# PSUM placement of the score-bound product and the theta-phi product in a fused attention and non-local block with seven-product matmuls

A Trainium2 kernel in Tile, reviewed for correctness before it was run.

## The reference

~~~python
import numpy as np
import jax
import jax.numpy as jnp
def _softmax(x, axis=-1):
    return jax.nn.softmax(x, axis=axis)
def _gelu(x):
    return jax.nn.gelu(x, approximate=True)
def _silu(x):
    return jax.nn.silu(x)
def _sigmoid(x):
    return jax.nn.sigmoid(x)
def _layernorm(x, axis=-1, eps=1e-5):
    m = jnp.mean(x, axis=axis, keepdims=True)
    v = jnp.var(x, axis=axis, keepdims=True)
    return (x - m) / jnp.sqrt(v + eps)
def _scatter_add(tgt, idx, src, axis=0):
    return tgt.at[idx].add(src)
def _segment_sum(src, seg, n):
    return jax.ops.segment_sum(src, seg, n)
kernel_name = 'mk_conv_seq_d2_conv_nchw512_272ffc'
def setup_inputs(seed: int = 0):
    np.random.seed(seed)
    _w = jnp.asarray
    def _rec_inputs():
        import jax
        import jax.numpy as jnp
        _gk = jax.random.key(seed)
        x = -0.0002928 + 1 * jax.random.normal(jax.random.fold_in(_gk, 1), (8, 512, 32, 32), jnp.float32)
        return x
    x = _rec_inputs()
    def _L0_conv_setup():
        import jax, jax.numpy as jnp
        import numpy as np
        HEADS = 8
        def _conv1x1(x, W, b):
            return jnp.einsum('bchw,oc->bohw', x, W) + b[None, :, None, None]
        key = jax.random.key(seed)
        ks = jax.random.split(key, 9)
        B, C, H, W = (8, 512, 32, 32)
        s = 0.02
        return {'x': jax.random.normal(ks[0], (B, C, H, W), dtype=jnp.float32), 'Wq': jax.random.normal(ks[1], (C, C), dtype=jnp.float32) * s, 'bq': jax.random.normal(ks[2], (C,), dtype=jnp.float32) * s, 'Wk': jax.random.normal(ks[3], (C, C), dtype=jnp.float32) * s, 'bk': jax.random.normal(ks[4], (C,), dtype=jnp.float32) * s, 'Wv': jax.random.normal(ks[5], (C, C), dtype=jnp.float32) * s, 'bv': jax.random.normal(ks[6], (C,), dtype=jnp.float32) * s, 'Wp': jax.random.normal(ks[7], (C, C), dtype=jnp.float32) * s, 'bp': jax.random.normal(ks[8], (C,), dtype=jnp.float32) * s}
    _L0_conv_all = _L0_conv_setup()
    _L0_conv_in = {k: v for k, v in _L0_conv_all.items() if k in ('Wq', 'bq', 'Wk', 'bk', 'Wv', 'bv', 'Wp', 'bp', )}
    del _L0_conv_all
    def _L1_conv_setup():
        import jax, jax.numpy as jnp
        import numpy as np
        B, C, H, W_DIM = (32, 512, 56, 56)
        C_INTER = C // 2
        EPS = 1e-05
        def _conv1x1(x, w, b):
            return jnp.einsum('bchw,oc->bohw', x, w) + b[None, :, None, None]
        key = jax.random.key(seed)
        ks = jax.random.split(key, 5)
        s_in = 1.0 / np.sqrt(C)
        s_mid = 1.0 / np.sqrt(C_INTER)
        return {'x': jax.random.normal(ks[0], (B, C, H, W_DIM), dtype=jnp.float32), 'g_w': jax.random.normal(ks[1], (C_INTER, C), dtype=jnp.float32) * s_in, 'g_b': jnp.zeros((C_INTER,), dtype=jnp.float32), 'theta_w': jax.random.normal(ks[2], (C_INTER, C), dtype=jnp.float32) * s_in, 'theta_b': jnp.zeros((C_INTER,), dtype=jnp.float32), 'phi_w': jax.random.normal(ks[3], (C_INTER, C), dtype=jnp.float32) * s_in, 'phi_b': jnp.zeros((C_INTER,), dtype=jnp.float32), 'W_w': jax.random.normal(ks[4], (C, C_INTER), dtype=jnp.float32) * s_mid, 'W_b': jnp.zeros((C,), dtype=jnp.float32), 'gamma': jnp.ones((C,), dtype=jnp.float32), 'beta': jnp.zeros((C,), dtype=jnp.float32)}
    _L1_conv_all = _L1_conv_setup()
    _L1_conv_in = {k: v for k, v in _L1_conv_all.items() if k in ('g_w', 'g_b', 'theta_w', 'theta_b', 'phi_w', 'phi_b', 'W_w', 'W_b', 'gamma', 'beta', )}
    del _L1_conv_all
    return {
        "x": x,
        "L0_conv_Wq": _L0_conv_in["Wq"],
        "L0_conv_bq": _L0_conv_in["bq"],
        "L0_conv_Wk": _L0_conv_in["Wk"],
        "L0_conv_bk": _L0_conv_in["bk"],
        "L0_conv_Wv": _L0_conv_in["Wv"],
        "L0_conv_bv": _L0_conv_in["bv"],
        "L0_conv_Wp": _L0_conv_in["Wp"],
        "L0_conv_bp": _L0_conv_in["bp"],
        "L1_conv_g_w": _L1_conv_in["g_w"],
        "L1_conv_g_b": _L1_conv_in["g_b"],
        "L1_conv_theta_w": _L1_conv_in["theta_w"],
        "L1_conv_theta_b": _L1_conv_in["theta_b"],
        "L1_conv_phi_w": _L1_conv_in["phi_w"],
        "L1_conv_phi_b": _L1_conv_in["phi_b"],
        "L1_conv_W_w": _L1_conv_in["W_w"],
        "L1_conv_W_b": _L1_conv_in["W_b"],
        "L1_conv_gamma": _L1_conv_in["gamma"],
        "L1_conv_beta": _L1_conv_in["beta"],
    }
def reference(x, L0_conv_Wq, L0_conv_bq, L0_conv_Wk, L0_conv_bk, L0_conv_Wv, L0_conv_bv, L0_conv_Wp, L0_conv_bp, L1_conv_g_w, L1_conv_g_b, L1_conv_theta_w, L1_conv_theta_b, L1_conv_phi_w, L1_conv_phi_b, L1_conv_W_w, L1_conv_W_b, L1_conv_gamma, L1_conv_beta):
    import jax
    import jax.numpy as jnp
    def _L0_conv_ref(x, Wq, bq, Wk, bk, Wv, bv, Wp, bp):
        import jax, jax.numpy as jnp
        import numpy as np
        HEADS = 8
        def _conv1x1(x, W, b):
            return jnp.einsum('bchw,oc->bohw', x, W) + b[None, :, None, None]
        B, C, H, W = x.shape
        h = HEADS
        d = C // h
        scale = jnp.asarray(d, x.dtype) ** (-0.5)
        q = _conv1x1(x, Wq, bq).reshape(B, h, d, H * W)
        k = _conv1x1(x, Wk, bk).reshape(B, h, d, H * W)
        v = _conv1x1(x, Wv, bv).reshape(B, h, d, H * W)
        attn = jax.nn.softmax(jnp.einsum('bhdn,bhdm->bhnm', q, k) * scale, axis=-1)
        out = jnp.einsum('bhnm,bhdm->bhdn', attn, v).reshape(B, C, H, W)
        return x + _conv1x1(out, Wp, bp)
    def _L1_conv_ref(x, g_w, g_b, theta_w, theta_b, phi_w, phi_b, W_w, W_b, gamma, beta):
        import jax, jax.numpy as jnp
        import numpy as np
        B, C, H, W_DIM = (32, 512, 56, 56)
        C_INTER = C // 2
        EPS = 1e-05
        def _conv1x1(x, w, b):
            return jnp.einsum('bchw,oc->bohw', x, w) + b[None, :, None, None]
        b, c, h, w = x.shape
        n = h * w
        g_x = _conv1x1(x, g_w, g_b).reshape(b, C_INTER, n)
        theta_x = _conv1x1(x, theta_w, theta_b).reshape(b, C_INTER, n)
        phi_x = _conv1x1(x, phi_w, phi_b).reshape(b, C_INTER, n)
        f_div_C = jnp.einsum('bcn,bdn->bcd', theta_x, phi_x) / n
        y = jnp.einsum('bcd,bdn->bcn', f_div_C, g_x).reshape(b, C_INTER, h, w)
        z = _conv1x1(y, W_w, W_b) + x
        mean = jnp.mean(z, axis=(0, 2, 3), keepdims=True)
        var = jnp.var(z, axis=(0, 2, 3), keepdims=True)
        z_hat = (z - mean) * jax.lax.rsqrt(var + EPS)
        return z_hat * gamma[None, :, None, None] + beta[None, :, None, None]
    def _gn(v, G=32, eps=1e-5):
        B_, C_, H_, W_ = v.shape
        g = v.reshape(B_, G, C_ // G, H_, W_)
        m = jnp.mean(g, axis=(2, 3, 4), keepdims=True)
        s = jnp.var(g, axis=(2, 3, 4), keepdims=True)
        return ((g - m) / jnp.sqrt(s + eps)).reshape(v.shape)
    def _ln_c(v, eps=1e-6):
        m = jnp.mean(v, axis=1, keepdims=True)
        s = jnp.var(v, axis=1, keepdims=True)
        return (v - m) / jnp.sqrt(s + eps)
    def _ln_t(v, eps=1e-5):
        m = jnp.mean(v, axis=-1, keepdims=True)
        s = jnp.var(v, axis=-1, keepdims=True)
        return (v - m) / jnp.sqrt(s + eps)
    def _to_tokens(v):
        B_, C_, H_, W_ = v.shape
        return v.reshape(B_, C_, H_ * W_).transpose(0, 2, 1)
    def _from_tokens(t, like):
        B_, C_, H_, W_ = like.shape
        return t.transpose(0, 2, 1).reshape(B_, C_, H_, W_)
    x = _L0_conv_ref(x, L0_conv_Wq, L0_conv_bq, L0_conv_Wk, L0_conv_bk, L0_conv_Wv, L0_conv_bv, L0_conv_Wp, L0_conv_bp)
    x = _L1_conv_ref(x, L1_conv_g_w, L1_conv_g_b, L1_conv_theta_w, L1_conv_theta_b, L1_conv_phi_w, L1_conv_phi_b, L1_conv_W_w, L1_conv_W_b, L1_conv_gamma, L1_conv_beta)
    return x
~~~

## The kernel before

This version deadlocked:

~~~text
DeadlockException: Deadlock detected!
Tile x_2_1412 (needed by I-1413, InstDMACopy from kernel.py::63) is waiting for a slot of tag 'x' of pool 'xp' (bufs=2); all of that tag's slots are held by x_0_96, x_1_341.
Tile w_WqT_2_1228 (needed by I-1229, InstDMACopy from kernel.py::86) is waiting for a slot of tag 'w' of pool 'wr' (bufs=3); all of that tag's slots are held by w_WgT_0_1134, w_WpT_0_979, w_tp_0_1074.
Tile bound_1_1186 (needed by I-1187, InstMatmult from kernel.py::199) is waiting for a slot of tag 's0' of pool 'psS' (bufs=1); all of that tag's slots are held by pp_0_0_1178.
If the tiles on a line above must be live at the same time, raise bufs= for their tag or give some of them another tag.
  line 601, in kernel: with tile.TileContext(nc) as tc:
~~~

~~~python
from contextlib import ExitStack
import concourse.bass as bass
import concourse.tile as tile
from concourse import mybir
from concourse.masks import make_identity
from concourse._compat import with_exitstack
F32 = mybir.dt.float32
I32 = mybir.dt.int32
AF = mybir.ActivationFunctionType
ALU = mybir.AluOpType
AX = mybir.AxisListType
PSUM = bass.MemoryType.PSUM
DRAM = bass.MemoryType.DRAM
P = 128
HEADS = 8
EPS = 1e-5
BOUND = 60.0
def attention_nonlocal_kernel(tc: tile.TileContext, a: dict, out: bass.AP):
    sound = unshifted(tc, a, out)
    with tc.If(sound < P):
        shifted(tc, a, out)
@with_exitstack
def unshifted(ctx: ExitStack, tc: tile.TileContext, a: dict, out: bass.AP):
    nc = tc.nc
    B, C, H, W = a["x"].shape
    N = H * W
    CC = C // P
    NB = N // P
    NH = N // 512
    D = C // HEADS
    SCALE = float(D) ** -0.5
    NPAIR = HEADS // 2
    CI = a["WgT"].shape[1]
    IC = CI // P
    KEEP = 2
    RUN = 4
    LEAD = 128
    const = ctx.enter_context(tc.tile_pool(name="const", bufs=1))
    small = ctx.enter_context(tc.tile_pool(name="small", bufs=4))
    xp = ctx.enter_context(tc.tile_pool(name="xp", bufs=2))
    mats = ctx.enter_context(tc.tile_pool(name="mats", bufs=1))
    wr = ctx.enter_context(tc.tile_pool(name="wr", bufs=3))
    w2 = ctx.enter_context(tc.tile_pool(name="w2", bufs=2))
    ring = ctx.enter_context(tc.tile_pool(name="ring", bufs=12))
    psS = ctx.enter_context(tc.tile_pool(name="psS", bufs=1, space=PSUM))
    psO = ctx.enter_context(tc.tile_pool(name="psO", bufs=2, space=PSUM))
    dram = ctx.enter_context(tc.tile_pool(name="dram", bufs=1, space=DRAM))
    x_v = a["x"].rearrange("b (cc p) h w -> b p cc (h w)", p=P)
    out_v = out.rearrange("b (cc p) h w -> b p cc (h w)", p=P)
    def pe(ins):
        tc.keep_in_program_order(ins)
    free = ["s0", "s1", "s2"]
    def bank(tag, name):
        return psS.tile([P, 2, 512], F32, tag=tag, name=name)
    def next_bank(name):
        free.append(free.pop(0))
        return bank(free[-1], name)
    def block(name):
        return ring.tile([P, 2, 512], F32, tag="e", name=name)
    def load_x(b):
        t = xp.tile([P, CC, N], F32, tag="x", name=f"x_{b}")
        for cc in range(CC):
            nc.sync.dma_start(t[:, cc, :], x_v[b, :, cc, :])
        return t
    def load_col(name):
        t = const.tile(list(a[name].shape), F32, tag=name, name=name)
        nc.scalar.dma_start(t, a[name])
        return t
    turned = {n: a[n].rearrange("(c p) f -> p c f", p=P) for n in ("WqT", "WvT", "WkT", "WpT", "WgT")}
    theta, phi = (a[n].rearrange("(c p) f -> p c f", p=P) for n in ("WthetaT", "WphiT"))
    kept, corner = {}, {}
    def quarter(name, m, k):
        ks = slice(k * CC // 2, (k + 1) * CC // 2)
        if name == "tp":
            return (theta, phi)[m][:, ks, :]
        half = turned[name].shape[2] // 2
        return turned[name][:, ks, m * half:(m + 1) * half]
    def weight_sums(w, a21, eng):
        for to, l, r, op in ((3, a21, w[:, 2], ALU.add), (4, w[:, 3], w[:, 0], ALU.subtract),
                             (5, w[:, 0], a21, ALU.subtract), (6, w[:, 1], w[:, 4], ALU.subtract)):
            eng.tensor_tensor(w[:, to], l, r, op)
    def load_w(name, b, dma, eng):
        half = quarter(name, 0, 0).shape[2]
        w = wr.tile([P, 7, 2, half], F32, tag="w", name=f"w_{name}_{b}")
        if b:
            dma.dma_start(w, kept[name])
            return w
        a21 = block(f"a21_{name}")[:, :, :half]
        for to, m, k in ((w[:, 0], 0, 0), (w[:, 1], 0, 1), (w[:, 2], 1, 1), (a21, 1, 0)):
            dma.dma_start(to, quarter(name, m, k))
        weight_sums(w, a21, eng)
        kept[name] = dram.tile([P, 7, 2, half], F32, tag=f"kept_{name}", name=f"kept_{name}")
        dma.dma_start(kept[name], w)
        corner[name] = a21
        return w
    def join_bias(w):
        for oc in range(CC):
            m, mc = divmod(oc, CC // 2)
            ps = next_bank(f"pbp_{oc}")
            for c in range(CC):
                k, kc = divmod(c, CC // 2)
                quarter = {(0, 0): w[:, 0], (0, 1): w[:, 1], (1, 0): corner["WpT"], (1, 1): w[:, 2]}[m, k]
                pe(nc.tensor.matmul(ps[:, 0, :1], quarter[:, kc, mc * P:(mc + 1) * P], bv[:, c:c + 1],
                                    start=(c == 0), stop=(c == CC - 1)))
            nc.vector.tensor_tensor(bp[:, oc:oc + 1], bp[:, oc:oc + 1], ps[:, 0, :1], ALU.add)
    def data_sums(quarters, name, width=2):
        b11, b12, b21, b22 = quarters
        t = [block(f"t{i}_{name}")[:, :width, :] for i in range(4)]
        nc.vector.tensor_tensor(t[0], b12, b11, ALU.subtract)
        nc.vector.tensor_tensor(t[1], b22, t[0], ALU.subtract)
        nc.vector.tensor_tensor(t[2], b22, b12, ALU.subtract)
        nc.vector.tensor_tensor(t[3], b21, t[1], ALU.subtract)
        return {"11": b11, "21": b21, "22": b22, "t1": t[0], "t2": t[1], "t3": t[2], "t4": t[3]}
    def quarters_of(t):
        return [t[:, k * CC // 2:(k + 1) * CC // 2, h * 512:(h + 1) * 512] for k in range(2) for h in range(NH)]
    SEVEN = (("11", 0, "11", 0, "11", True), ("s1t1", 3, "t1", 1, "22", True), ("s2t2", 4, "t2", 0, "12", True),
             ("s4", 6, "22", 1, "12", False), ("s3t3", 5, "t3", 0, "22", False), ("12", 1, "21", 2, "11", False),
             ("t4", 2, "t4", 0, "21", True))
    def seven(name, w, data, positions_out, first, add, between=None):
        nk, half = w.shape[2], w.shape[3]
        tags = list(free)
        slots, begun = {}, set()
        for n, (what, wi, di, s, to, is_first) in enumerate(SEVEN):
            if s not in slots:
                slots[s] = bank(tags[s], f"{name}_{s}")
            ps, d = slots[s], data[di]
            if positions_out:
                parts = [(ps.rearrange("p h (i f) -> p (h i) f", f=half)[:, i, :], i * half // 512,
                          lambda k, i=i: d[:, k, i * P:(i + 1) * P], lambda k: w[:, wi, k, :])
                         for i in range(512 // P)]
            else:
                parts = [(ps[:, m, :], m, lambda k, m=m: w[:, wi, k, m * P:(m + 1) * P], lambda k: d[:, k, :])
                         for m in range(half // P)]
            for to_ps, at, lhsT, rhs in parts:
                for k in range(nk):
                    pe(nc.tensor.matmul(to_ps, lhsT(k), rhs(k), start=(s, at) not in begun, stop=(k == nk - 1),
                                        skip_group_check=True))
                    begun.add((s, at))
            (first if is_first else add)(to, ps)
            if between and n in between:
                between[n]()
        free[:] = [tags[1], tags[2], tags[0]]
    def rows(q):
        return slice((int(q[0]) - 1) * CC // 2, int(q[0]) * CC // 2)
    def cols(q):
        return slice((int(q[1]) - 1) * 512, int(q[1]) * 512)
    def add_to(t):
        def add(q, ps):
            at = t[:, rows(q), cols(q)]
            nc.vector.tensor_tensor(at, at, ps, ALU.add)
        return add
    w = {"q": load_w("WqT", 0, nc.scalar, nc.vector)}
    xt = load_x(0)
    w["v"] = load_w("WvT", 0, nc.scalar, nc.gpsimd)
    w["k"] = load_w("WkT", 0, nc.scalar, nc.gpsimd)
    bq, bk, bv, bp, gb, wb = (load_col(n) for n in ("bq", "bk", "bvc", "bp", "gb", "Wb"))
    gamma, beta = load_col("gamma"), load_col("beta")
    tpb = const.tile([P, 2, 1, CI], F32, tag="tpb", name="tpb")
    nc.sync.dma_start(tpb[:, 0, 0, :], a["theta_b"].partition_broadcast(P))
    nc.sync.dma_start(tpb[:, 1, 0, :], a["phi_b"].partition_broadcast(P))
    ww = const.tile([P, IC, C], F32, tag="ww", name="ww")
    nc.sync.dma_start(ww, a["WwT"].rearrange("(c p) f -> p c f", p=P))
    ones = const.tile([P, D], F32, tag="ones", name="ones")
    nc.vector.memset(ones, 1.0)
    eps = const.tile([P, 1], F32, tag="eps", name="eps")
    nc.vector.memset(eps, EPS)
    stats = const.tile([P, CC, B * NH, 6], F32, tag="stats", name="stats")
    heads = const.tile([P, P], F32, tag="heads", name="heads")
    nc.vector.memset(heads, 0.0)
    for j in range(2):
        nc.vector.memset(heads[j * D:(j + 1) * D, j * D:(j + 1) * D], 1.0)
    gates = const.tile([P, B * NPAIR], F32, tag="gates", name="gates")
    spill = [dram.tile([P, CC, N], F32, tag=f"spill{b}", name=f"spill{b}") for b in range(B - KEEP)]
    def halves(t):
        return t.rearrange("p (h n) -> p h n", h=NH)
    def heads_of(b, what, w, bias, data):
        t = mats.tile([P, CC, N], F32, tag=what, name=f"{what}_{b}")
        peak = small.tile([P, CC], F32, tag=f"peak_{what}", name=f"peak_{what}_{b}")
        def first(q, ps):
            for m in range(2):
                c = rows(q).start + m
                nc.scalar.activation(t[:, c, cols(q)], ps[:, m, :], AF.Identity, bias=bias[:, c:c + 1])
        seven(f"p{what}_{b}", w, data, False, first, add_to(t))
        for c in range(CC):
            nc.vector.tensor_reduce(peak[:, c:c + 1], t[:, c, :], AX.X, ALU.max, apply_absolute_value=True)
        return t, peak
    def values(b, w, data):
        v = mats.tile([P, NB, C], F32, tag="v", name=f"v_{b}")
        def at(q):
            return v[:, (int(q[1]) - 1) * NB // 2:int(q[1]) * NB // 2, (int(q[0]) - 1) * C // 2:int(q[0]) * C // 2]
        def as_v(ps):
            return ps.rearrange("p h (i f) -> p (h i) f", f=C // 2)
        seven(f"pv_{b}", w, data, True, lambda q, ps: nc.scalar.copy(at(q), as_v(ps)),
              lambda q, ps: nc.vector.tensor_tensor(at(q), at(q), as_v(ps), ALU.add))
        return v
    def bound_scores(b, q, k, peak_q, peak_k):
        nc.vector.tensor_tensor(peak_q, peak_q, peak_k, ALU.mult)
        ps = next_bank(f"bound_{b}")
        pe(nc.tensor.matmul(ps[:, 0, :CC], heads, peak_q, start=True, stop=True))
        gate = gates[:, b * NPAIR:(b + 1) * NPAIR]
        nc.vector.tensor_scalar(gate, ps[:, 0, :CC], BOUND / SCALE, 1.0, ALU.is_le, ALU.mult)
        for p in range(NPAIR):
            nc.gpsimd.tensor_scalar(q[:, p, :], q[:, p, :], gate[:, p:p + 1], 1.0, ALU.mult, ALU.mult)
    def attention(b, q, k, v, before_last):
        o = mats.tile([P, CC, N], F32, tag="o", name=f"o_{b}")
        steps = [(p, h, m) for p in range(NPAIR) for h in range(NH) for m in range(NB)]
        runs = [steps[i:i + RUN] for i in range(0, len(steps), RUN)]
        es, accs, sums = {}, {}, {}
        def scores(run):
            for p, h, m in run:
                ps = next_bank(f"ps_{b}_{p}_{h}_{m}")
                for j in range(2):
                    r = slice(j * D, (j + 1) * D)
                    pe(nc.tensor.matmul(ps[:, j, :], k[r, p, m * P:(m + 1) * P], q[r, p, h * 512:(h + 1) * 512],
                                        start=True, stop=True))
                e = block(f"e_{b}_{p}_{h}_{m}")
                nc.scalar.activation(e, ps, AF.Exp, scale=SCALE)
                es[p, h, m] = e
                if m == 1:
                    accs[p, h] = w2.tile([P, 2, 512], F32, tag="acc", name=f"acc_{b}_{p}_{h}")
                    nc.vector.tensor_tensor(accs[p, h], es[p, h, 0], e, ALU.add)
                elif m > 1:
                    nc.vector.tensor_tensor(accs[p, h], accs[p, h], e, ALU.add)
        def columns(ps, lhsT, rhs, start, stop, lead):
            for j in range(2):
                to, l, r = ps[j * D:(j + 1) * D, :], lhsT(j), rhs(j)
                if lead and j == 0:
                    pe(nc.tensor.matmul(to[:, :LEAD], l, r[:, :LEAD], start=start, stop=False, skip_group_check=True))
                    pe(nc.tensor.matmul(to[:, LEAD:], l, r[:, LEAD:], start=False, stop=stop, skip_group_check=True))
                else:
                    pe(nc.tensor.matmul(to, l, r, start=start, stop=stop, skip_group_check=True))
        def normalize(p, h, lead):
            s = slice(h * 512, (h + 1) * 512)
            ps = psO.tile([P, 512], F32, tag="o", name=f"psum_{b}_{p}_{h}")
            acc = accs.pop((p, h))
            columns(ps, lambda j: ones, lambda j: acc[:, j, :], True, True, lead)
            ri = w2.tile([P, 512], F32, tag="ri", name=f"ri_{b}_{p}_{h}")
            nc.vector.reciprocal(ri, ps)
            nc.vector.tensor_tensor(o[:, p, s], o[:, p, s], ri, ALU.mult)
        def weighted(run, due):
            lead = True
            if due:
                normalize(*due.pop(), True)
                lead = False
            for p, h, m in run:
                if m == 0:
                    sums[p, h] = psO.tile([P, 512], F32, tag="o", name=f"po_{b}_{p}_{h}")
                ps, e = sums[p, h], es.pop((p, h, m))
                columns(ps, lambda j: v[:, m, (2 * p + j) * D:(2 * p + j + 1) * D], lambda j: e[:, j, :],
                        m == 0, m == NB - 1, lead)
                lead = False
                if m == NB - 1:
                    nc.scalar.copy(o[:, p, h * 512:(h + 1) * 512], sums.pop((p, h)))
                    due.append((p, h))
        due = []
        for i, run in enumerate(runs):
            scores(run)
            if i:
                weighted(runs[i - 1], due)
        before_last()
        weighted(runs[-1], due)
        normalize(*due.pop(), False)
        return o
    def project(b, xt, o, w, between):
        def first(q, ps):
            for m in range(2):
                c = rows(q).start + m
                at = xt[:, c, cols(q)]
                nc.vector.scalar_tensor_tensor(at, ps[:, m, :], bp[:, c:c + 1], at, ALU.add, ALU.add)
        seven(f"pp_{b}", w, data_sums(quarters_of(o), f"o_{b}"), False, first, add_to(xt), between)
    def theta_phi(b, w, data):
        tp = mats.tile([P, NB, 2 * CI], F32, tag="o", name=f"tp_{b}")
        def at(q):
            return tp[:, (int(q[1]) - 1) * NB // 2:int(q[1]) * NB // 2, (int(q[0]) - 1) * CI:int(q[0]) * CI]
        def as_tp(ps):
            return ps.rearrange("p h (i f) -> p (h i) f", f=CI)
        seven(f"ptp_{b}", w, data, True,
              lambda q, ps: nc.vector.tensor_tensor(
                  at(q), as_tp(ps), tpb[:, int(q[0]) - 1].to_broadcast([P, NB // 2, CI]), ALU.add),
              lambda q, ps: nc.vector.tensor_tensor(at(q), at(q), as_tp(ps), ALU.add))
        return tp
    def nonlocal_(b, xt, data, tp, wg):
        g = [w2.tile([P, N], F32, tag="acc", name=f"g_{b}_{d}") for d in range(IC)]
        f = w2.tile([P, IC, CI], F32, tag="ri", name=f"f_{b}")
        def make_f():
            ps = bank(free[2], f"pf_{b}")
            for c in range(IC):
                for i in range(NB):
                    pe(nc.tensor.matmul(ps[:, c, :CI], tp[:, i, c * P:(c + 1) * P], tp[:, i, CI:],
                                        start=(i == 0), stop=(i == NB - 1)))
            nc.scalar.mul(f, ps[:, :, :CI], 1.0 / N)
        def part(q):
            return g[int(q[0]) - 1][:, cols(q)]
        def first(q, ps):
            d = int(q[0]) - 1
            nc.scalar.activation(part(q), ps[:, 0, :], AF.Identity, bias=gb[:, d:d + 1])
        seven(f"pg_{b}", wg, data, False, first,
              lambda q, ps: nc.vector.tensor_tensor(part(q), part(q), ps[:, 0, :], ALU.add), {5: make_f})
        wf = block(f"wf_{b}")
        ws = block(f"ws_{b}")
        ps = next_bank(f"pwf_{b}")
        for d in range(IC):
            for c in range(IC):
                pe(nc.tensor.matmul(ps[:, d, :], f[:, c, d * P:(d + 1) * P], ww[:, c, :],
                                    start=(c == 0), stop=(c == IC - 1)))
        nc.scalar.copy(wf, ps)
        half = C // 2
        w = [wf[:, 0, :half], wf[:, 1, :half], wf[:, 1, half:]] + [ws[:, i, j * half:(j + 1) * half]
                                                                 for i in range(2) for j in range(2)]
        tg = block(f"tg0_{b}"), block(f"tg1_{b}")
        t = [tg[i // 2][:, i % 2, :] for i in range(4)]
        b11, b12, b21, b22 = (g[k][:, h * 512:(h + 1) * 512] for k in range(2) for h in range(NH))
        for to, l, r in ((t[0], b12, b11), (t[1], b22, t[0]), (t[2], b22, b12), (t[3], b21, t[1])):
            nc.vector.tensor_tensor(to, l, r, ALU.subtract)
        for to, l, r, op in ((3, wf[:, 0, half:], w[2], ALU.add), (4, w[3], w[0], ALU.subtract),
                             (5, w[0], wf[:, 0, half:], ALU.subtract), (6, w[1], w[4], ALU.subtract)):
            nc.vector.tensor_tensor(w[to], l, r, op)
        class Blocks:
            shape = (P, 7, 1, half)
            def __getitem__(self, at):
                _, i, k, m = at
                return w[i][:, m]
        def first_z(q, ps):
            for m in range(2):
                c = rows(q).start + m
                at = xt[:, c, cols(q)]
                nc.vector.scalar_tensor_tensor(at, ps[:, m, :], wb[:, c:c + 1], at, ALU.add, ALU.add)
        data = {"11": b11, "21": b21, "22": b22, "t1": t[0], "t2": t[1], "t3": t[2], "t4": t[3]}
        data = {n: d.rearrange("p (k n) -> p k n", k=1) for n, d in data.items()}
        seven(f"pz_{b}", Blocks(), data, False, first_z, add_to(xt))
        for oc in range(CC):
            for h in range(NH):
                nc.vector.bn_stats(stats[:, oc, b * NH + h, :], xt[:, oc, h * 512:(h + 1) * 512])
            if b < B - KEEP:
                nc.sync.dma_start(spill[b][:, oc, :], xt[:, oc, :])
    z = {}
    def reload(b, tag):
        t = mats.tile([P, CC, N], F32, tag=tag, name=f"z_{b}")
        for cc in range(CC):
            nc.sync.dma_start(t[:, cc, :], spill[b][:, cc, :])
        z[b] = [t[:, cc, :] for cc in range(CC)]
    def reload_chunks(b):
        z[b] = []
        for cc in range(CC):
            t = block(f"z_{b}_{cc}").rearrange("p h n -> p (h n)")
            nc.sync.dma_start(t, spill[b][:, cc, :])
            z[b].append(t)
    data = data_sums(quarters_of(xt), "x_0")
    q, peak_q = heads_of(0, "q", w["q"], bq, data)
    v = values(0, w["v"], data)
    k, peak_k = heads_of(0, "k", w["k"], bk, data)
    bound_scores(0, q, k, peak_q, peak_k)
    for b in range(B):
        last = b == B - 1
        nxt = {}
        if not last:
            nxt["x"] = load_x(b + 1)
        else:
            w["p"], w["tp"], w["g"] = (load_w(n, b, nc.sync, None) for n in ("WpT", "tp", "WgT"))
        def before_last():
            if not last:
                nxt["data"] = data_sums(quarters_of(nxt["x"]), f"x_{b + 1}")
                nxt["q"], nxt["peak_q"] = heads_of(b + 1, "q", w["q"], bq, nxt["data"])
                w["p"] = load_w("WpT", b, nc.sync, nc.gpsimd)
        o = attention(b, q, k, v, before_last)
        between = None
        if not last:
            v = values(b + 1, w["v"], nxt["data"])
            w["tp"] = load_w("tp", b, nc.sync, nc.gpsimd)
            k, peak_k = heads_of(b + 1, "k", w["k"], bk, nxt["data"])
            w["g"] = load_w("WgT", b, nc.sync, nc.gpsimd)
            q, peak_q = nxt["q"], nxt["peak_q"]
            between = {0: lambda: bound_scores(b + 1, q, k, peak_q, peak_k)}
        else:
            for i, tag in enumerate("vqk"):
                reload(i, tag)
        if b == 0:
            join_bias(w["p"])
        project(b, xt, o, w["p"], between)
        if b < B - 2:
            w["q"] = load_w("WqT", b + 2, nc.sync, None)
        data = data_sums(quarters_of(xt), f"x1_{b}")
        tp = theta_phi(b, w["tp"], data)
        if b < B - 2:
            w["v"] = load_w("WvT", b + 2, nc.sync, None)
        nonlocal_(b, xt, data, tp, w["g"])
        if b < B - 2:
            w["k"] = load_w("WkT", b + 2, nc.sync, None)
        if b >= B - KEEP:
            z[b] = [xt[:, cc, :] for cc in range(CC)]
        xt = nxt.get("x")
    reload(3, "o")
    for b in range(4, B - KEEP):
        reload_chunks(b)
    good = const.tile([P, 1], F32, tag="good", name="good")
    nc.vector.tensor_reduce(good, gates, AX.X, ALU.min)
    ps = psO.tile([P, 512], F32, tag="o", name="count")
    pe(nc.tensor.matmul(ps[:D, :1], ones, good, start=True, stop=True))
    count = const.tile([1, 1], I32, tag="count", name="count_i")
    nc.vector.tensor_copy(count, ps[:1, :1])
    sound = nc.values_load(count, min_val=0, max_val=P)
    mv = const.tile([P, CC, 2], F32, tag="mv", name="mv")
    for cc in range(CC):
        nc.vector.bn_aggr(mv[:, cc, :], stats[:, cc, :, :].rearrange("p s k -> p (s k)"))
    rstd = const.tile([P, CC], F32, tag="rstd", name="rstd")
    nc.scalar.activation(rstd, mv[:, :, 1], AF.Sqrt, bias=eps)
    nc.vector.reciprocal(rstd, rstd)
    gs = const.tile([P, CC], F32, tag="gs", name="gs")
    nc.vector.tensor_tensor(gs, rstd, gamma, ALU.mult)
    for b in sorted(z, reverse=True):
        for cc in range(CC):
            t = z[b][cc]
            nc.vector.tensor_scalar(t, t, mv[:, cc, 0:1], gs[:, cc:cc + 1], ALU.subtract, ALU.mult)
            nc.scalar.activation(t, t, AF.Identity, bias=beta[:, cc:cc + 1])
            nc.sync.dma_start(out_v[b, :, cc, :], t)
    return sound
@with_exitstack
def shifted(ctx: ExitStack, tc: tile.TileContext, a: dict, out: bass.AP):
    nc = tc.nc
    B, C, H, W = a["x"].shape
    N = H * W
    CC, NB, NH, D = C // P, N // P, N // 512, C // HEADS
    CI = a["WgT"].shape[1]
    IC = CI // P
    const = ctx.enter_context(tc.tile_pool(name="gconst", bufs=1))
    work = ctx.enter_context(tc.tile_pool(name="gwork", bufs=1))
    two = ctx.enter_context(tc.tile_pool(name="gtwo", bufs=2))
    ps2 = ctx.enter_context(tc.tile_pool(name="gps2", bufs=2, space=PSUM))
    ps1 = ctx.enter_context(tc.tile_pool(name="gps1", bufs=2, space=PSUM))
    dram = ctx.enter_context(tc.tile_pool(name="gdram", bufs=1, space=DRAM))
    x_v = a["x"].rearrange("b (cc p) h w -> b p cc (h w)", p=P)
    out_v = out.rearrange("b (cc p) h w -> b p cc (h w)", p=P)
    def load_w(name):
        k, m = a[name].shape
        t = const.tile([P, k // P, m], F32, tag=name, name=f"g_{name}")
        nc.sync.dma_start(t, a[name].rearrange("(c p) f -> p c f", p=P))
        return t
    def load_col(name):
        t = const.tile(list(a[name].shape), F32, tag=name, name=f"g_{name}")
        nc.sync.dma_start(t, a[name])
        return t
    def load_row(name):
        t = const.tile([P, a[name].shape[0]], F32, tag=name, name=f"g_{name}")
        nc.sync.dma_start(t, a[name].partition_broadcast(P))
        return t
    wq, wk, wv, wp, wth, wph, wg, ww = (
        load_w(n) for n in ("WqT", "WkT", "WvT", "WpT", "WthetaT", "WphiT", "WgT", "WwT"))
    bq, bk, bp, gb, wb, gamma, beta = (load_col(n) for n in ("bq", "bk", "bp", "gb", "Wb", "gamma", "beta"))
    bv, thb, phb = (load_row(n) for n in ("bv", "theta_b", "phi_b"))
    ident = const.tile([P, P], F32, tag="ident", name="g_ident")
    make_identity(nc, ident)
    eps = const.tile([P, 1], F32, tag="eps", name="g_eps")
    nc.vector.memset(eps, EPS)
    stats_d = dram.tile([B, P, CC, NH, 6], F32, tag="stats", name="g_stats")
    def mm(n, pairs, name):
        ps = ps1.tile([P, 512], F32, tag="mm", name=name)
        for i, (l, r) in enumerate(pairs):
            nc.tensor.matmul(ps[:, :n], l, r, start=(i == 0), stop=(i == len(pairs) - 1))
        return ps[:, :n]
    def image(b):
        xt = work.tile([P, CC, N], F32, tag="x", name="g_x")
        nc.sync.dma_start(xt, x_v[bass.ds(b, 1)].rearrange("b p cc n -> p (b cc) n"))
        v = work.tile([P, NB, C], F32, tag="v", name="g_v")
        o = work.tile([P, CC, N], F32, tag="o", name="g_o")
        for i in range(NB):
            ps = mm(C, [(xt[:, c, i * P:(i + 1) * P], wv[:, c, :]) for c in range(CC)], "g_pv")
            nc.vector.tensor_tensor(v[:, i, :], ps, bv, ALU.add)
        for p in range(HEADS // 2):
            co = slice(p * P, (p + 1) * P)
            q = two.tile([P, N], F32, tag="q", name="g_q")
            k = two.tile([P, N], F32, tag="k", name="g_k")
            for h in range(NH):
                s = slice(h * 512, (h + 1) * 512)
                ps = mm(512, [(wq[:, c, co], xt[:, c, s]) for c in range(CC)], "g_pq")
                nc.vector.tensor_scalar(q[:, s], ps, bq[:, p:p + 1], float(D) ** -0.5, ALU.add, ALU.mult)
                ps = mm(512, [(wk[:, c, co], xt[:, c, s]) for c in range(CC)], "g_pk")
                nc.scalar.activation(k[:, s], ps, AF.Identity, bias=bk[:, p:p + 1])
            for i in range(NB):
                pav = ps1.tile([P, 512], F32, tag="mm", name="g_pav")
                for j in range(2):
                    r = slice(j * D, (j + 1) * D)
                    ps = ps2.tile([P, N], F32, tag="s", name="g_ps")
                    for h in range(NH):
                        s = slice(h * 512, (h + 1) * 512)
                        nc.tensor.matmul(ps[:, s], q[r, i * P:(i + 1) * P], k[r, s], start=True, stop=True)
                    nm = two.tile([P, 1], F32, tag="nm", name="g_nm")
                    nc.vector.tensor_reduce(nm, ps, AX.X, ALU.max, negate=True)
                    e = two.tile([P, N], F32, tag="e", name="g_e")
                    sm = two.tile([P, 1], F32, tag="sm", name="g_sm")
                    nc.scalar.activation(e, ps, AF.Exp, bias=nm, accum_out=sm)
                    rs = two.tile([P, 1], F32, tag="rs", name="g_rs")
                    nc.vector.reciprocal(rs, sm)
                    nc.vector.tensor_scalar(e, e, rs, 1.0, ALU.mult, ALU.mult)
                    pt = ps2.tile([P, N], F32, tag="s", name="g_pst")
                    for m in range(NB):
                        nc.tensor.transpose(pt[:, m * P:(m + 1) * P], e[:, m * P:(m + 1) * P], ident)
                    et = two.tile([P, N], F32, tag="et", name="g_et")
                    nc.vector.tensor_copy(et, pt)
                    for m in range(NB):
                        nc.tensor.matmul(pav[r, :P], v[:, m, (2 * p + j) * D:(2 * p + j + 1) * D],
                                         et[:, m * P:(m + 1) * P], start=(m == 0), stop=(m == NB - 1))
                nc.vector.tensor_copy(o[:, p, i * P:(i + 1) * P], pav[:, :P])
        for oc in range(CC):
            for h in range(NH):
                s = slice(h * 512, (h + 1) * 512)
                ps = mm(512, [(wp[:, c, oc * P:(oc + 1) * P], o[:, c, s]) for c in range(CC)], "g_pp")
                nc.vector.scalar_tensor_tensor(
                    xt[:, oc, s], ps, bp[:, oc:oc + 1], xt[:, oc, s], ALU.add, ALU.add)
        th = work.tile([P, NB, CI], F32, tag="v", name="g_th")
        ph = work.tile([P, NB, CI], F32, tag="o", name="g_ph")
        for t, w, bias in ((th, wth, thb), (ph, wph, phb)):
            for i in range(NB):
                ps = mm(CI, [(xt[:, c, i * P:(i + 1) * P], w[:, c, :]) for c in range(CC)], "g_ptp")
                nc.vector.tensor_tensor(t[:, i, :], ps, bias, ALU.add)
        f = work.tile([P, IC, CI], F32, tag="f", name="g_f")
        for c in range(IC):
            ps = mm(CI, [(th[:, i, c * P:(c + 1) * P], ph[:, i, :]) for i in range(NB)], "g_pf")
            nc.scalar.mul(f[:, c, :], ps, 1.0 / N)
        g = work.tile([P, IC, N], F32, tag="g", name="g_g")
        for d in range(IC):
            for h in range(NH):
                s = slice(h * 512, (h + 1) * 512)
                ps = mm(512, [(wg[:, c, d * P:(d + 1) * P], xt[:, c, s]) for c in range(CC)], "g_pg")
                nc.scalar.activation(g[:, d, s], ps, AF.Identity, bias=gb[:, d:d + 1])
        wf = work.tile([P, IC, C], F32, tag="wf", name="g_wf")
        for d in range(IC):
            ps = mm(C, [(f[:, c, d * P:(d + 1) * P], ww[:, c, :]) for c in range(IC)], "g_pwf")
            nc.scalar.copy(wf[:, d, :], ps)
        st = work.tile([P, CC, NH, 6], F32, tag="st", name="g_st")
        for oc in range(CC):
            for h in range(NH):
                s = slice(h * 512, (h + 1) * 512)
                ps = mm(512, [(wf[:, d, oc * P:(oc + 1) * P], g[:, d, s]) for d in range(IC)], "g_pz")
                nc.vector.scalar_tensor_tensor(
                    xt[:, oc, s], ps, wb[:, oc:oc + 1], xt[:, oc, s], ALU.add, ALU.add)
                nc.vector.bn_stats(st[:, oc, h, :], xt[:, oc, s])
        nc.sync.dma_start(out_v[bass.ds(b, 1)].rearrange("b p cc n -> p (b cc) n"), xt)
        nc.sync.dma_start(stats_d[bass.ds(b, 1)].rearrange("b p c h k -> p (b c) h k"), st)
    with tc.For_i(0, B, 1) as b:
        image(b)
    stats = const.tile([P, B, CC, NH, 6], F32, tag="stats", name="g_stats_all")
    nc.sync.dma_start(stats, stats_d.rearrange("b p c h k -> p b c h k"))
    mv = const.tile([P, CC, 2], F32, tag="mv", name="g_mv")
    for cc in range(CC):
        one = work.tile([P, B, NH, 6], F32, tag="one", name="g_one")
        nc.vector.tensor_copy(one, stats[:, :, cc, :, :])
        nc.vector.bn_aggr(mv[:, cc, :], one.rearrange("p b h k -> p (b h k)"))
    rstd = const.tile([P, CC], F32, tag="rstd", name="g_rstd")
    nc.scalar.activation(rstd, mv[:, :, 1], AF.Sqrt, bias=eps)
    nc.vector.reciprocal(rstd, rstd)
    gs = const.tile([P, CC], F32, tag="gs", name="g_gs")
    nc.vector.tensor_tensor(gs, rstd, gamma, ALU.mult)
    with tc.For_i(0, B, 1) as b:
        t = work.tile([P, CC, N], F32, tag="x", name="g_z")
        at = out_v[bass.ds(b, 1)].rearrange("b p cc n -> p (b cc) n")
        nc.sync.dma_start(t, at)
        for cc in range(CC):
            nc.vector.tensor_scalar(
                t[:, cc, :], t[:, cc, :], mv[:, cc, 0:1], gs[:, cc:cc + 1], ALU.subtract, ALU.mult)
            nc.scalar.activation(t[:, cc, :], t[:, cc, :], AF.Identity, bias=beta[:, cc:cc + 1])
        nc.sync.dma_start(at, t)
def kernel(**inputs):
    import numpy as np
    import concourse.bacc as bacc
    from concourse.bass_utils import run_bass_kernel_spmd
    def whole(v):
        return np.ascontiguousarray(np.asarray(v))
    def turned(v):
        return np.ascontiguousarray(np.asarray(v).T)
    def columns(v):
        return np.ascontiguousarray(np.asarray(v).reshape(-1, P).T)
    l0, l1 = "L0_conv_", "L1_conv_"
    given = {
        "x": whole(inputs["x"]),
        "WqT": turned(inputs[l0 + "Wq"]),
        "WkT": turned(inputs[l0 + "Wk"]),
        "WvT": turned(inputs[l0 + "Wv"]),
        "WpT": turned(inputs[l0 + "Wp"]),
        "bq": columns(inputs[l0 + "bq"]),
        "bk": columns(inputs[l0 + "bk"]),
        "bv": whole(inputs[l0 + "bv"]),
        "bvc": columns(inputs[l0 + "bv"]),
        "bp": columns(inputs[l0 + "bp"]),
        "WgT": turned(inputs[l1 + "g_w"]),
        "WthetaT": turned(inputs[l1 + "theta_w"]),
        "WphiT": turned(inputs[l1 + "phi_w"]),
        "WwT": turned(inputs[l1 + "W_w"]),
        "gb": columns(inputs[l1 + "g_b"]),
        "theta_b": whole(inputs[l1 + "theta_b"]),
        "phi_b": whole(inputs[l1 + "phi_b"]),
        "Wb": columns(inputs[l1 + "W_b"]),
        "gamma": columns(inputs[l1 + "gamma"]),
        "beta": columns(inputs[l1 + "beta"]),
    }
    nc = bacc.Bacc("TRN2", target_bir_lowering=False, num_devices=1)
    aps = {
        n: nc.dram_tensor(f"in_{n}_dram", v.shape, mybir.dt.from_np(v.dtype), kind="ExternalInput").ap()
        for n, v in given.items()
    }
    out = nc.dram_tensor("out_0_dram", given["x"].shape, F32, kind="ExternalOutput").ap()
    with tile.TileContext(nc) as tc:
        attention_nonlocal_kernel(tc, aps, out)
    r = run_bass_kernel_spmd(nc, [{f"in_{n}_dram": v for n, v in given.items()}], core_ids=[0])
    return r.results[0]["out_0_dram"]
~~~

## The change

The kernel runs eight images through attention, a non-local block and a batch norm, with the large 1x1 convolutions done as seven block products that accumulate in three two-bank PSUM tags. Two small products are issued in the middle of such a sequence: the bound on the attention scores of the next image, and the theta-phi matrix `f`. Both now take a one-bank tile from `psO`, whose two slots are idle outside attention, so they no longer compete with the banks that `seven` holds open. The two halves of `f` are packed side by side into one bank.

~~~diff
--- before.py
+++ after.py
@@ -194,12 +194,12 @@
               lambda q, ps: nc.vector.tensor_tensor(at(q), at(q), as_v(ps), ALU.add))
         return v
     def bound_scores(b, q, k, peak_q, peak_k):
         nc.vector.tensor_tensor(peak_q, peak_q, peak_k, ALU.mult)
-        ps = next_bank(f"bound_{b}")
-        pe(nc.tensor.matmul(ps[:, 0, :CC], heads, peak_q, start=True, stop=True))
+        ps = psO.tile([P, 512], F32, tag="o", name=f"bound_{b}")
+        pe(nc.tensor.matmul(ps[:, :CC], heads, peak_q, start=True, stop=True))
         gate = gates[:, b * NPAIR:(b + 1) * NPAIR]
-        nc.vector.tensor_scalar(gate, ps[:, 0, :CC], BOUND / SCALE, 1.0, ALU.is_le, ALU.mult)
+        nc.vector.tensor_scalar(gate, ps[:, :CC], BOUND / SCALE, 1.0, ALU.is_le, ALU.mult)
         for p in range(NPAIR):
             nc.gpsimd.tensor_scalar(q[:, p, :], q[:, p, :], gate[:, p:p + 1], 1.0, ALU.mult, ALU.mult)
     def attention(b, q, k, v, before_last):
         o = mats.tile([P, CC, N], F32, tag="o", name=f"o_{b}")
@@ -282,14 +282,14 @@
     def nonlocal_(b, xt, data, tp, wg):
         g = [w2.tile([P, N], F32, tag="acc", name=f"g_{b}_{d}") for d in range(IC)]
         f = w2.tile([P, IC, CI], F32, tag="ri", name=f"f_{b}")
         def make_f():
-            ps = bank(free[2], f"pf_{b}")
+            ps = psO.tile([P, 512], F32, tag="o", name=f"pf_{b}").rearrange("p (c d) -> p c d", c=IC)
             for c in range(IC):
                 for i in range(NB):
-                    pe(nc.tensor.matmul(ps[:, c, :CI], tp[:, i, c * P:(c + 1) * P], tp[:, i, CI:],
+                    pe(nc.tensor.matmul(ps[:, c, :], tp[:, i, c * P:(c + 1) * P], tp[:, i, CI:],
                                         start=(i == 0), stop=(i == NB - 1)))
-            nc.scalar.mul(f, ps[:, :, :CI], 1.0 / N)
+            nc.scalar.mul(f, ps, 1.0 / N)
         def part(q):
             return g[int(q[0]) - 1][:, cols(q)]
         def first(q, ps):
             d = int(q[0]) - 1
~~~

## The check

The check is the build for the chip, then a run in the instruction-level simulator with its race detector on. The run must end, and the outputs must be finite and agree with the reference within bounds. The ways it can end:

A. it passes
B. a data race: two accesses to the same memory (SBUF, PSUM or DRAM) that nothing orders, a PSUM bank conflict among them
C. a semaphore race: a wait that different increments can meet, or an increment or clear that is not ordered with a wait and can change what the wait sees
D. deadlock or hang: instructions wait on each other for ever, whether the build finds the cycle, the simulator stops, or the run times out
E. NaN or inf turns up in an output or on the way
F. wrong values: finite, but they differ from the reference by more than the check allows
G. a read of memory that was never written or still holds another tile's data, or an access out of bounds
H. the build refuses the kernel: no space, an operand or instruction that the hardware rules do not allow, or a check of the builder such as low-precision accumulation
I. the chip stops the program with an error

## The review, before the run

**Cause of the old deadlock.** `seven` holds `slots[0]` through products 0, 2, 4 and 6. `bound_scores` runs after product 0 and used to take the same tag through `next_bank`, while `pe(...)` keeps matmuls in program order. The bound matmul therefore waited for a tile whose last matmul came after it. With `psO.tile(... tag="o", name=f"bound_{b}")` that edge is gone. `free` is also no longer rotated by `bound_scores` in the middle of `seven`, so `tags` and `free` agree until its last line sets `free`.

**`psO` slots, two of tag "o".** First writes run in PE order: the last `po`, the last `psum`, `bound_{b+1}`, `pf_b`, then the first `po` of the next image.
- `po` is released by `nc.scalar.copy(o...)` and `psum` by `nc.vector.reciprocal`. Both come before `project`.
- `bound` is released by the `tensor_scalar` into `gate`. It needs only `peak_q` and `peak_k`, which come from earlier matmuls.
- `pf` is released by `nc.scalar.mul(f, ps, ...)`. It needs `tp`, complete before `pg`, and an `ri` slot, whose attention users are finished.
- No release depends on a later matmul, so no cycle was found.

**PSUM size.** Three tags of two banks plus two slots of one bank make eight banks, as before.

**Packed `pf` bank.** This is the least trusted changed line. Groups c=0 and c=1 now share a bank and all quadrants, and each sets `start` at i=0. The Trainium skill page on PSUM says a starting matmul clears written-bits over the whole bank but leaves the data. It warns only about groups open at once. Here c=0 finishes its eight matmuls with `stop` before c=1 starts, so columns 0–255 stay intact and 256–511 are overwritten and then accumulated. The single reader follows both. Shapes agree: 512 = IC 2 × CI 256, and `f` is [128, 2, 256].

**`psS` rotation.** The next `seven` starts on the old `tags[1]` (last read at product 3), then `tags[2]` (product 5), then `tags[0]` (product 6). Each has its reader before reuse. `make_f` no longer touches these tags.

**Later code, not yet reached by the scheduler.**
- `wr`, three slots: p replaces q, tp replaces v and g replaces k, each after its last matmul. The loads for b+2 reverse this. At b=7 the three loads replace image 6's p, tp and g.
- `xp`, two slots: x_{b+1} needs x_{b-1}, which has been spilled by then. Images 6 and 7 stay resident.
- `ring`, twelve slots: attention needs about eight, and `before_last` needs four e, four t and one a21. At the end, eight z chunks join four tiles from `nonlocal_`, which are released anyway.
- `w2` "acc": at most two accumulators are live, and the `g` tiles come after them.
- `mats`: q is rewritten after all scores; `tp` takes the place of `o` after `project`.

**Values.** The seven products match the Winograd form: C11=P1+P2, C12=P1+P6+P5+P3, C22=P1+P6+P7+P5, and C21 with t4 = b21−t2 added. `Blocks` gives the same quarters for `wf`. The value bias is folded through `join_bias`, with the corner quarter still held in `ring`. The bound sums roughly 64 × 2–3 against 60·8 = 480, so the gates are 1 and the `If` body is skipped at run time.

**Uninitialised reads.** `ps[:, :CC]` is written whole by the bound matmul, and `pf` fills all 512 columns. Weight tiles are complete before the store to `kept`.

**Ordering.** The in-place gpsimd scaling of `q`, the spills and the reloads all go through tracked tiles. PE writes and readers of one bank are serialised by Tile.

**Residual doubt.** SBUF is nearly full, about 207 of 208 KiB, though unchanged. Everything after the first `project` is scheduled here for the first time.

Chances: A 77%, B 3%, C 1%, D 8%, E 1%, F 4%, G 2%, H 3%, I 1%.
Forecast: A.

## The result

The version passed the check. It also gave the right result on a Trainium2 chip.

## Why

**The old cycle is gone.** In code order the holder comes first. Product 0 of `seven("pp_0", ...)` writes `pp_0_0` in tag s0, and `between[0]` then calls `bound_scores(1, ...)`. There the old `next_bank` did `free.append(free.pop(0))`, and `free[0]` was the tag that `seven` had just given to `slots[0]`. So `bound_1` asked for s0, which has one slot.

The holder was still needed after the waiter: products 2, 4 and 6 of `SEVEN` use slot 0. `pe(...)` puts those matmuls behind the bound matmul. The waiter needed the holder's release, and that release needed matmuls queued behind the waiter. The tool message names this pair.

By reading, its other two lines are consequences. `x_2` and `w_WqT_2` both come after `project(0, ...)` in the code, and the tiles they wait for cannot be released until that call finishes.

With `ps = psO.tile([P, 512], F32, tag="o", name=f"bound_{b}")` the matmul no longer asks for anything that `seven` holds.

**`psO` does not form a new cycle.** Before `bound_1`, both slots belong to attention tiles. These are read out by `nc.scalar.copy(o[:, p, h * 512:(h + 1) * 512], sums.pop((p, h)))` and `nc.vector.reciprocal(ri, ps)`, issued before `project`. The bound tile is freed by the `tensor_scalar` into `gate`, and the `pf` tile by `nc.scalar.mul(f, ps, 1.0 / N)`. Neither reader needs a later matmul.

A tile that a later product must still extend could break this, as the old placement shows for a tag with one slot. Keeping six banks in `psS` and two in `psO` also leaves no room for a third pool. A new pool for the bound would have gone over eight banks (not run).

**The packed `f` bank.** Both groups of `make_f` now lie in one 2 KiB bank: c=0 in columns 0–255 and c=1 in 256–511. The `start` of c=1 clears the bank's written-bits but leaves the data of c=0. That is harmless because the c loop is outside and the i loop inside, so c=0 has added its eighth matmul before c=1 starts.

With the two loops swapped, the `start` of c=1 would clear the bits of c=0. The next c=0 matmul would then overwrite its first term, giving finite but wrong values unless a check of the builder or simulator refused it first (not run).

**Accumulation in `seven`.** With `positions_out`, two groups stay open in one bank, and `start=(s, at) not in begun` sets the flag only on the first matmul of each bank. A `start=(k == 0)` instead would overwrite the running sums of slots 0 and 1 (not run).

**Weights and ring.** At image 0 the corner quarter of `WpT` must live in the ring until `join_bias`. By count at most about eleven of twelve slots are then held: three corner tiles, four sums of x and four of `o`.

**Not settled.** The passing run contains both edits, so it does not test them apart. The old `pf` tile took `free[2]`, which is slot 2. Its last product is 5, and `make_f` runs after that product's reader, so by reading it would probably not have blocked. It was not run without the bound's deadlock. Nothing printed shows whether `with tc.If(sound < P)` was taken, so the numbers of `shifted` are not known to have been exercised.

## On a chip

A simulator pass does not show how the engines' real timing meets on a PSUM bank; the Trainium skill's PSUM page says that a collision there makes the run complete with an error status and can corrupt data, and that written-bits persist from earlier kernels on the core. Here, in `unshifted`, the first matmul of each PSUM tile in each bank and quadrant sets `start`, by the code; some later groups in the same bank begin without it and rely on the bits that this matmul cleared. The reported chip run gave the right result.

## The review in hindsight

The forecast was right. The deciding step was placing the old holder and waiter: "`seven` holds `slots[0]` through products 0, 2, 4 and 6", with the bound issued after product 0 on the same tag. It then closed the replacement by naming the reader that frees each `psO` tile it listed and checking that "No release depends on a later matmul".

It also singled out the packed `pf` bank as the least trusted line and settled it by loop order, which is the right test.

Two statements carry less support than the rest. "SBUF is nearly full, about 207 of 208 KiB" is given without its sum, though the tile shapes do add up to about that. "The `If` body is skipped at run time" rests on an estimate of the score bound, and no printed result confirms it. Neither affects the verdict. The review does not say that the `make_f` edit was probably unnecessary for the deadlock.

## What to carry to other kernels

When a helper is called in the middle of a sequence that holds PSUM tiles open, check whether its tile has the tag of one of them. With one slot and matmuls kept in program order, a tile that must still be extended later cannot be released for the helper. When two accumulation groups are packed into one bank and share a quadrant, check that the first ends before a matmul with `start` begins the second, since the Trainium skill's PSUM page says a starting matmul clears the bits of the whole bank over the quadrants it writes.
